# A change to a kernel

A Trainium2 kernel in raw Bass. Each change is traced through the code before it is run; then its result is given, and at the end why.

## The inputs

From the reference program:

~~~python
kernel_name = 'mk_decoder_postln_d1_seqx_r4_81aeb2'
~~~

The reference program's inputs, by name, type and shape:

~~~text
x: float32 [8, 112, 256]
ctx_1024: float32 [8, 375, 256]
mask_1x1xSxS2_ik0: int32 [1, 1, 112, 375]
L0_attn_w_qkv: float32 [256, 3072]
L0_attn_w_out: float32 [1024, 256]
L0_attn_b_out: float32 [256]
L0_xattn_Wq: float32 [256, 256]
L0_xattn_bq: float32 [256]
L0_xattn_Wk: float32 [256, 256]
L0_xattn_bk: float32 [256]
L0_xattn_Wv: float32 [256, 256]
L0_xattn_bv: float32 [256]
L0_xattn_Wo: float32 [256, 256]
L0_xattn_bo: float32 [256]
L0_ffn_up: float32 [8, 512, 256]
L0_ffn_gate: float32 [8, 512, 256]
L0_ffn_down: float32 [8, 256, 512]
L0_ffn_router: float32 [8, 256]
L0_ffn_w_up_s: float32 [512, 256]
L0_ffn_w_gate_s: float32 [512, 256]
L0_ffn_w_down_s: float32 [256, 512]
~~~

## The kernel

This version passes the check below. Parts that the changes do not touch are left out, as marked.

~~~python
from contextlib import ExitStack
import concourse.bass as bass
from concourse import mybir
dt = mybir.dt
F32, F32R, BF16, I32, U32 = dt.float32, dt.float32r, dt.bfloat16, dt.int32, dt.uint32
ALU = mybir.AluOpType
ACT = mybir.ActivationFunctionType
AX = mybir.AxisListType
B, S, C = 8, 112, 256
KC = C // 128
H = 16
D1 = 64
INNER = H * D1
G1 = 4
S2 = 375
KT = 3
SK = S2 // KT
D2 = C // H
VP = 32
E, HID = 8, 512
HT = HID // 128
T = B * S
# ... lines 23 to 29 stand in the diff
    with ctx:
        def sb(name, shape, d=F32):
            return ctx.enter_context(nc.sbuf_tensor(name, shape, d))
        def sem(name):
            return ctx.enter_context(nc.semaphore(name))
        def sems(name, n):
            return [sem(f"{name}_{j}") for j in range(n)]
# ... lines 37 to 44 stand in the diff
        wx = sb("wx", [128, 4, KC, C])
        cols = sb("cols", [128, 2, KC])
        rows = sb("rows", [128, 3, C])
        ybuf = sb("ybuf", [S, 2, C])
# ... lines 49 to 52 left out
        xb = sb("xb", [S, 2, C])
        ugs = sb("ugs", [128, KC, 2 * HID])
        dns = sb("dns", [128, HT, C])
# ... lines 56 to 61 stand in the diff
            top[0] += n
            assert top[0] <= ARENA
            return arena[:, top[0] - n:top[0]]
        wqkv = carve(KC * 3 * INNER).rearrange("p (k n) -> p k n", k=KC)
        wout = carve(INNER // 128 * C).rearrange("p (k n) -> p k n", n=C)
        xT = [carve(KC * S).rearrange("p (k n) -> p k n", k=KC) for _ in range(2)]
        v1 = [carve(INNER)[0:S] for _ in range(2)]
        qT = [carve(8 * S).rearrange("p (k n) -> p k n", k=8) for _ in range(2)]
        kT = [carve(8 * S).rearrange("p (k n) -> p k n", k=8) for _ in range(2)]
# ... lines 71 to 93 stand in the diff
        rc2 = sb("rc2", [S, H])
        on2T = sb("on2T", [128, KC, S])
        mask_i = sb("mask_i", [S, S2], I32)
        mask0 = sb("mask0", [S, S2])
# ... lines 98 to 104 stand in the diff
        routerT = sb("routerT", [128, KC, E])
        upto = sb("upto", [S, S])
        ones = sb("ones", [S, 128])
        logit = sb("logit", [S, B, E])
# ... lines 109 to 111 left out
        onehot = sb("onehot", [S, B, E])
        incl = sb("incl", [S, B, E])
        cnt = sb("cnt", [128, B + 1, E])
        fills = sb("fills", [128, E, 7])
        ntile = sb("ntile", [128, E])
        ends = sb("ends", [128, E + 1])
        pos = sb("pos", [S, B, E])
# ... lines 119 to 121 left out
        eidx = sb("eidx", [128, E])
        tiles_i = sb("tiles_i", [1, ROUTED_TILES])
        past = sb("past", [1, ROUTED_TILES, E - 1])
        expertf = sb("expertf", [1, ROUTED_TILES])
        expert = sb("expert", [1, ROUTED_TILES], I32)
# ... lines 127 to 133 stand in the diff
        ygat = xres
        mv3 = sb("mv3", [S, B, 2])
        st3 = sb("st3", [S, B, 6])
        ve3 = sb("ve3", [S, B])
        rs3 = sb("rs3", [S, B])
        pause = sem("pause")
        consts = sem("consts")
        w_loaded = {n: sem(f"w_{n}") for n in ("v", "q", "k", "out", "x", "small", "mask", "shared")}
        w_experts = sem("w_experts")
        xT_loaded = sems("xT_loaded", 2)
        zeroed = sem("zeroed")
        proj1 = sems("proj1", 6)
        evac1 = sems("evac1", 6)
        scores1 = sems("scores1", 4)
        max1 = sems("max1", 4)
        exp1 = sems("exp1", 4)
        rcp1 = sem("rcp1")
        norm1 = sems("norm1", 4)
        turn1 = sems("turn1", 4)
        pt1 = sems("pt1", 4)
        pv1 = sems("pv1", 4)
        ot1 = sems("ot1", 2)
        wout1 = sem("wout1")
        xb1 = sem("xb1")
        y1, st1, ag1, ve1, rstd1, x1_done = (sem(n) for n in ("y1", "st1", "ag1", "ve1", "rstd1", "x1_done"))
        ctx_loaded = sems("ctx_loaded", 2)
        prep = sem("prep")
        q_any = sem("q_any")
        v2_ones = sem("v2_ones")
# ... lines 163 to 175 stand in the diff
        y2, st2, ag2, ve2, rstd2, x2_done, x2_kept = (sem(n) for n in ("y2", "st2", "ag2", "ve2", "rstd2", "x2_done", "x2_kept"))
        x2t_pe, x2t_sb = sem("x2t_pe"), sem("x2t_sb")
        s_logit, s_route, s_incl, s_eload = sem("s_logit"), sem("s_route"), sem("s_incl"), sem("s_eload")
        sh_gu, sh_g, sh_h, sh_y, sh_ysb = (sem(n) for n in ("sh_gu", "sh_g", "sh_h", "sh_y", "sh_ysb"))
        scattered, gathered = sem("scattered"), sem("gathered")
        xs_loaded, ys_stored = sems("xs_loaded", 2), sems("ys_stored", 2)
        xst_pe, xst_sb, gu_pe, g_sb, h_sb, ht_pe, ht_sb, yr_pe, yr_sb = (
            sem(n) for n in ("xst_pe", "xst_sb", "gu_pe", "g_sb", "h_sb", "ht_pe", "ht_sb", "yr_pe", "yr_sb"))
        fin, ve3s, rstd3, done3, stored = sem("fin"), sem("ve3s"), sem("rstd3"), sem("done3"), sem("stored")
        PE_S1, PE_J1, PE_T1, PE_U1, PE_W1 = bank[0:2], bank[2:4], bank[4], bank[5:7], bank[7]
        PE_S2, PE_T2, PE_V2, PE_M2, PE_J2 = bank[0:3], bank[3:5], bank[5], bank[6], bank[7]
        def head1(g, n):
            return 2 * G1 * (g // 2) + 2 * n + g % 2
        def heads_done(b, h):
            return b * (H // 4) + (h // 4 + 1)
        def over_batches(eng, step):
            for p in range(2):
                step(p, p, 0, p == 0, False)
            with eng.Fori(1, PAIRS - 1) as i:
                for p in range(2):
# ... lines 196 to 201 stand in the diff
        def _(sp):
            for p in range(2):
                sp.dma_start(xT[p], a["xT"][p]).then_inc(xT_loaded[p], 16)
            for n, part in (("v", 2), ("q", 0), ("k", 1)):
                cut = slice(part * INNER, (part + 1) * INNER)
                sp.dma_start(wqkv[:, :, cut], a["wqkv"][:, :, cut]).then_inc(w_loaded[n], 16)
            sp.dma_start(wout, a["wout"]).then_inc(w_loaded["out"], 16)
            sp.dma_start(xres[:], a["x"]).then_inc(w_loaded["x"], 16)
            for j, n in enumerate(("b_out", "bv", "bo")):
                sp.dma_start(rows[:, j, :], a[n].to_broadcast([128, C])).then_inc(w_loaded["small"], 16)
            sp.dma_start(mask_i[:], a["mask"]).then_inc(w_loaded["mask"], 16)
            sp.dma_start(cols[:, 0, :], a["bq"]).then_inc(w_loaded["small"], 16)
            sp.dma_start(cols[:, 1, :], a["bk"]).then_inc(w_loaded["small"], 16)
            sp.dma_start(routerT[:], a["router"]).then_inc(w_loaded["small"], 16)
            for j, n in enumerate(("wq", "wk", "wv", "wo")):
                sp.dma_start(wx[:, j], a[n]).then_inc(w_loaded["small"], 16)
            for p in range(2):
                sp.dma_start(ctxT[:, p], a["ctxT"][p]).then_inc(ctx_loaded[p], 16)
            sp.dma_start(ugs[:], a["ug"][E]).then_inc(w_loaded["shared"], 16)
            sp.dma_start(dns[:], a["dn"][E]).then_inc(w_loaded["shared"], 16)
            def load_xT(b, p, i):
                sp.wait_ge(proj1[5], b - 1)
                sp.dma_start(xT[p], a["xT"][b]).then_inc(xT_loaded[p], 16)
            with sp.Fori(1, PAIRS) as i:
                for p in range(2):
                    load_xT(i * 2 + p, p, i)
            sp.wait_ge(consts, 3)
# ... lines 229 to 242 stand in the diff
                sp.dma_start(xs[:, p], slots_x[bass.ds(t * TILE, TILE), :]).then_inc(xs_loaded[p], 16)
            def store_tile(t, p):
                sp.wait_ge(yr_sb, t + 1)
                sp.dma_start(slots_y[bass.ds(t * TILE, TILE), :], yr[:, p]).then_inc(ys_stored[p], 16)
            sp.wait_ge(scattered, 16 * B)
            for p in range(2):
                load_tile(p, p, True)
            with sp.Fori(0, ROUTED_TILES // 2 - 1) as i:
# ... lines 251 to 255 left out
            for b in range(B):
                sp.wait_ge(done3, b + 1)
                sp.dma_start(out[b], ygat[:, b]).then_inc(stored, 16)
            sp.wait_ge(stored, 16 * B)
        @block.gpsimd
        def _(g):
            g.memset(ident[:], 0.0).then_inc(consts, 1)
            g.memset(minus_half[:], -0.5).then_inc(consts, 1)
            g.memset(zeros[:], 0.0).then_inc(consts, 1)
            g.wait_ge(consts, 3)
# ... lines 266 to 272 stand in the diff
            g.wait_ge(v2_ones, 1)
            g.memset(v2[:, :, :, :, D2:D2 + 1], 1.0).then_inc(v2_ones, 1)
            g.wait_ge(consts, 6)
            g.affine_select(out=upto[:], in_=ones[:, 0:S], compare_op=ALU.is_ge, fill=0.0, base=0,
                            pattern=[[1, S]], channel_multiplier=-1).then_inc(consts, 1)
            g.iota(steps7[:], pattern=[[TILE, 7]], base=0, channel_multiplier=0,
                   allow_small_or_imprecise_dtypes=True).then_inc(consts, 1)
            g.iota(eidx[:], pattern=[[1, E]], base=0, channel_multiplier=0,
                   allow_small_or_imprecise_dtypes=True).then_inc(consts, 1)
            g.iota(tiles_i[:], pattern=[[1, ROUTED_TILES]], base=0, channel_multiplier=0,
                   allow_small_or_imprecise_dtypes=True).then_inc(consts, 1)
            g.wait_ge(w_loaded["x"], 16)
            g.wait_ge(w_loaded["small"], 16 * 10)
            def stage1(b, p, i, first, last):
                if not (isinstance(b, int) and b < 2):
                    g.wait_ge(y1, b - 1)
                g.tensor_tensor(xb[:, p], xres[:, b], rows[0:S, 0], ALU.add).then_inc(xb1, 1)
                g.wait_ge(ve1, b + 1)
                g.tensor_tensor(rstd[:, p:p + 1], veps[:, p:p + 1], minus_half[:], ALU.pow).then_inc(rstd1, 1)
            over_batches(g, stage1)
            def copy_x1(b, p, first):
# ... lines 294 to 296 left out
                    g.wait_ge(xb2, b - 1)
                g.sem_inc(pause, 1)
                g.tensor_copy(x1c[:, p], xres[:, b]).then_inc(x1c_done, 1)
# ... lines 300 to 305 stand in the diff
                g.tensor_tensor(xb[:, p], x1c[:, p], rows[0:S, 2], ALU.add).then_inc(xb2, 1)
                if not first:
                    tail(b - 1, 1 - p)
            def tail(b, p):
                g.wait_ge(ve2, b + 1)
                g.tensor_tensor(rstd[:, p:p + 1], veps[:, p:p + 1], minus_half[:], ALU.pow).then_inc(rstd2, 1)
# ... lines 312 to 318 stand in the diff
            g.wait_ge(zeroed, 16 * ROUTED_TILES)
            g.wait_ge(x2_kept, B)
            for b in range(B):
                g.indirect_dma_start(slots_x, bass.IndirectOffsetOnAxis(slot[:, b:b + 1], 0), xres[:, b], None).then_inc(scattered, 16)
            for p in range(2):
                g.wait_ge(ys_stored[p], 16 * (ROUTED_TILES // 2))
            for b in range(B):
                g.indirect_dma_start(ygat[:, b], None, slots_y, bass.IndirectOffsetOnAxis(slot[:, b:b + 1], 0)).then_inc(gathered, 16)
# ... lines 327 to 330 left out
        def _(pe):
            pe.wait_ge(consts, 4)
# ... lines 333 to 424 left out
            def project_q(b, p):
                pe.wait_ge(x1t_sb, b + 1)
                for m in range(KC):
                    for k in range(KC):
                        mm = pe.matmul(M[:, m * S:(m + 1) * S], wx[:, 0, k, m * 128:(m + 1) * 128], x1T[:, k, :],
                                       start=(k == 0), stop=(k == KC - 1))
                mm.then_inc(q_pe, 1)
            def project_k(m, b, p, i, first):
# ... lines 433 to 463 stand in the diff
                    pe.wait_ge(pt2[(h - 2) % 4], heads_done(b, h - 2))
# ... lines 465 to 483 stand in the diff
                    mm = pe.transpose(M[0:S, n * 128:(n + 1) * 128], oT2[:, n, :], ident[:])
                mm.then_inc(on_pe, 1)
            def turn_on(b):
                pe.wait_ge(on_sb, b + 1)
                for k in range(KC):
                    mm = pe.transpose(M[:, k * S:(k + 1) * S], o2[:, k * 128:(k + 1) * 128], ident[0:S, 0:S])
                mm.then_inc(ont_pe, 1)
            def out2(b):
                pe.wait_ge(ont_sb, b + 1)
                for k in range(KC):
                    mm = pe.matmul(M[0:S, 0:C], on2T[:, k, :], wx[:, 3, k, :], start=(k == 0), stop=(k == KC - 1))
                mm.then_inc(wo_pe, 1)
            def turn_x2(b, p):
                pe.wait_ge(x2_done, b + 1)
                for k in range(KC):
                    mm = pe.transpose(M[:, k * S:(k + 1) * S], x2c[:, p, k * 128:(k + 1) * 128], ident[0:S, 0:S])
                mm.then_inc(x2t_pe, 1)
            pe.wait_ge(prep, 5)
            pe.wait_ge(y1, B)
# ... lines 503 to 516 stand in the diff
                    if not (isinstance(b, int) and b < 2):
                        pe.wait_ge(x2t_sb, b - 1)
                    turn_x1(b + 1, 1 - p, False)
                def turn_o_prev():
# ... lines 521 to 555 stand in the diff
            out2(B - 1)
            turn_x2(B - 1, 1)
            pe.wait_ge(x2t_sb, B)
            for b in range(B):
                for k in range(KC):
                    mm = pe.matmul(bank[0][0:S, b * E:(b + 1) * E], x2T[:, k, b * S:(b + 1) * S], routerT[:, k, :],
# ... lines 562 to 591 left out
            pe.wait_ge(w_experts, 32 * E)
# ... lines 593 to 626 left out
            last = ROUTED_TILES - 1
# ... lines 628 to 651 left out
        def _(act):
            def evac_v(c, b, p, first):
                act.wait_ge(proj1[c], b + 1)
                if not first:
                    act.wait_ge(pv1[3], b - 1)
                act.activation(v1[p][:, 512 * c:512 * (c + 1)], PE_J1[c][0:S, :], ACT.Copy).then_inc(evac1[c], 1)
            def exps(g, b, first):
# ... lines 659 to 661 left out
                for n in range(G1):
                    h = G1 * g + n
                    e = act.activation(p1[g][:, n, :], PE_S1[g % 2][0:S, n * S:(n + 1) * S], ACT.Exp,
                                       bias=nm1[:, h:h + 1], accum_out=rs1[:, h:h + 1])
# ... lines 666 to 674 left out
            def stage1(b, p, i, first, last):
                early = isinstance(b, int) and b < 2
                exps(0, b, first)
                exps(1, b, first)
                if not last:
                    evac_v(0, b + 1, 1 - p, first)
                exps(2, b, first)
                if not last:
                    evac_v(1, b + 1, 1 - p, first)
                exps(3, b, first)
# ... lines 685 to 709 stand in the diff
                    act.wait_ge(x1t_pe, b + 1)
                    act.activation(x1T[:], PE_M2[:, 0:KC * S].rearrange("p (k n) -> p k n", k=KC), ACT.Copy).then_inc(x1t_sb, 1)
                if kind == "on":
                    act.wait_ge(ont_pe, b + 1)
                    act.activation(on2T[:], PE_M2[:, 0:KC * S].rearrange("p (k n) -> p k n", k=KC), ACT.Copy).then_inc(ont_sb, 1)
                if kind == "x2":
                    act.wait_ge(x2t_pe, b + 1)
                    act.activation(x2T[:, :, bass.ds(b * S, S)], PE_M2[:, 0:KC * S].rearrange("p (k n) -> p k n", k=KC),
                                   ACT.Copy).then_inc(x2t_sb, 1)
# ... lines 719 to 742 stand in the diff
                act.wait_ge(sh_gu, n + 1)
                if n >= 1:
                    act.wait_ge(sh_h, n)
                act.activation(gs[:], bank[2 + 2 * (n % 2)][:, 0:4 * S], ACT.Silu).then_inc(sh_g, 1)
            def tile(t, p, first):
# ... lines 748 to 752 left out
                act.activation(hrT[:, p], bank[1][:].rearrange("p (k n) -> p k n", k=HT), ACT.Copy).then_inc(ht_sb, 1)
            def tile_ahead(t, p):
# ... lines 755 to 758 left out
                act.activation(hrT[:, p], bank[1][:].rearrange("p (k n) -> p k n", k=HT), ACT.Copy).then_inc(ht_sb, 1)
            act.wait_ge(gu_pe, 1)
            act.wait_ge(sh_h, 2 * HT)
# ... lines 762 to 767 left out
            act.activation(hrT[:, 1], bank[1][:].rearrange("p (k n) -> p k n", k=HT), ACT.Copy).then_inc(ht_sb, 1)
        @block.vector
        def _(v):
            v.wait_ge(w_loaded["mask"], 16)
            v.tensor_scalar(mask0[:], mask_i[:], 0.0, None, ALU.is_equal).then_inc(prep, 1)
            v.wait_ge(prep, 1)
            v.tensor_reduce(allm[:], mask0[:], AX.X, ALU.min).then_inc(prep, 1)
            v.wait_ge(prep, 2)
            v.tensor_scalar(anym[:], allm[:], -1.0, 1.0, ALU.mult, ALU.add).then_inc(prep, 1)
            v.wait_ge(prep, 3)
# ... lines 778 to 786 stand in the diff
                    v.wait_ge(scores1[3], b - 1)
                dst = (qT if c < 4 else kT)[p][:, 4 * (c % 2):4 * (c % 2) + 4, :]
                v.tensor_scalar(dst, PE_J1[c % 2][:, 0:4 * S].rearrange("p (k n) -> p k n", k=4),
                                D1 ** -0.5 if c < 4 else 1.0, None, ALU.mult).then_inc(evac1[c], 1)
            def rowmax(g, b, first):
# ... lines 792 to 794 left out
                v.tensor_reduce(nm1[:, G1 * g:G1 * g + G1], PE_S1[g % 2][0:S, 0:G1 * S].rearrange("p (k n) -> p k n", k=G1),
                                AX.X, ALU.max, negate=True).then_inc(max1[g], 1)
            def normalise(g, b):
# ... lines 798 to 801 left out
                v.tensor_tensor(p1[g], p1[g], rc1[:, c].unsqueeze(2).to_broadcast([S, G1, S]), ALU.mult).then_inc(norm1[g], 1)
            def evac_pt(g, b, first):
                v.wait_ge(turn1[g], b + 1)
                if g >= 2:
                    v.wait_ge(pv1[g - 2], b + 1)
                elif not first:
                    v.wait_ge(pv1[g + 2], b)
                v.tensor_copy(pT1[g % 2], PE_T1[0:S, 0:G1 * S].rearrange("p (k n) -> p k n", k=G1)).then_inc(pt1[g], 1)
            def layernorm_a(src, done, added, b, p, sy, ss, sa, sv):
                v.wait_ge(done, b + 1)
                v.wait_ge(added, b + 1)
                v.tensor_tensor(ybuf[:, p], src, xb[:, p], ALU.add).then_inc(sy, 1)
# ... lines 814 to 816 left out
                v.sem_inc(pause, 1)
                v.bn_aggr(mv[:, p], stats[:, p]).then_inc(sa, 1)
                v.wait_ge(sa, b + 1)
                v.tensor_scalar(veps[:, p:p + 1], mv[:, p, 1:2], EPS, None, ALU.add).then_inc(sv, 1)
            def ln1_a(b, p):
                layernorm_a(PE_W1[0:S, 0:C], wout1, xb1, b, p, y1, st1, ag1, ve1)
            def ln1_b(b, p):
                v.wait_ge(rstd1, b + 1)
                v.tensor_scalar(xres[:, b], ybuf[:, p], mv[:, p, 0:1], rstd[:, p:p + 1], ALU.subtract, ALU.mult).then_inc(x1_done, 1)
            for c in range(2, 6):
                evac_qk(c, 0, 0, True)
            def stage1(b, p, i, first, last):
# ... lines 829 to 846 left out
                evac_pt(2, b, first)
                if not last:
                    evac_qk(4, b + 1, 1 - p, first)
                evac_pt(3, b, first)
                if not last:
                    evac_qk(5, b + 1, 1 - p, first)
            over_batches(v, stage1)
# ... lines 854 to 890 stand in the diff
            def normalise2(b):
                o = PE_M2[0:S, :].rearrange("p (h d) -> p h d", h=H)
                v.wait_ge(on_pe, b + 1)
                v.reciprocal(rc2[:].unsqueeze(2), o[:, :, D2:D2 + 1]).then_inc(rc_done, 1)
                v.wait_ge(rc_done, b + 1)
                v.tensor_tensor(o2[:].rearrange("p (h d) -> p h d", h=H), o[:, :, 0:D2],
                                rc2[:].unsqueeze(2).to_broadcast([S, H, D2]), ALU.mult).then_inc(on_sb, 1)
            def ln2_a(b, p):
                layernorm_a(PE_M2[0:S, 0:C], wo_pe, xb2, b, p, y2, st2, ag2, ve2)
            def ln2_b(b, p, early):
                v.wait_ge(rstd2, b + 1)
                if not early:
# ... lines 903 to 933 stand in the diff
            n = [0]
            def chain(ins):
# ... lines 936 to 939 left out
            chain(v.tensor_copy(logit[:], bank[0][0:S, 0:B * E].rearrange("p (b e) -> p b e", b=B)))
# ... lines 941 to 946 left out
            v.wait_ge(consts, 10)
# ... lines 948 to 950 left out
            def shared_product(k):
                v.wait_ge(sh_g, k + 1)
                v.tensor_tensor(hTs[:, k % HT, :], gs[:], bank[3 + 2 * (k % 2)][:, 0:4 * S], ALU.mult).then_inc(sh_h, 1)
# ... lines 954 to 964 left out
            for e in range(E):
                if e == 0:
                    v.tensor_copy(ends[:, 1:2], ntile[:, 0:1]).then_inc(s_eload, 1)
                else:
                    v.wait_ge(s_eload, e)
                    v.tensor_tensor(ends[:, e + 1:e + 2], ends[:, e:e + 1], ntile[:, e:e + 1], ALU.add).then_inc(s_eload, 1)
            v.wait_ge(s_eload, E)
# ... lines 972 to 983 left out
            def shared_sum(b):
                v.wait_ge(sh_y, b + 1)
                v.tensor_tensor(ysh[:, b], bank[6 + b % 2][0:S, 0:C], xres[:, b], ALU.add).then_inc(sh_ysb, 1)
# ... lines 987 to 1002 left out
            def product(t, p, early):
# ... lines 1004 to 1006 left out
                v.tensor_tensor(hr[:, p], gr[:], bank[4 + p][:], ALU.mult).then_inc(h_sb, 1)
            def evac_y(t, p, i, early):
# ... lines 1009 to 1011 left out
                v.tensor_copy(yr[:, p], bank[6][:, 0:C]).then_inc(yr_sb, 1)
# ... lines 1013 to 1034 left out
            def final(b):
                v.wait_ge(rstd3, b + 1)
                v.tensor_scalar(ygat[:, b], ysh[:, b], mv3[:, b, 0:1], rs3[:, b:b + 1], ALU.subtract, ALU.mult).then_inc(done3, 1)
# ... lines 1038 to 1075 left out
        "ug": np.stack([tiles(np.concatenate([a, b]).T) for a, b in zip(gates, ups)]),
        "dn": np.stack([tiles(d.T) for d in downs]),
# ... lines 1078 to 1084 left out
~~~

## The check

Each version is built for the chip and then run in the instruction-level simulator with its race detector on. The run must end, and the outputs must be finite and agree with the reference within bounds. A version can fail by a data race, a semaphore race, a deadlock, NaN or inf, wrong values, a read of memory that it has not written, or a refusal by the build. The simulator fills memory that was never written with NaN and refuses most reads of bytes that still belong to an earlier tile.

## Change 1, to the kernel above

~~~diff
--- before.py
+++ after.py
@@ -23,7 +23,12 @@
 TILE = 128
 ROUTED_TILES = (T - E) // TILE + E
 EPS = 1e-5
-MASKED = -1e30
+MASKED = 1e30
+S2P = S2 + 1
+PAIRS_H = H // 2
+PARTS_K, PARTS_Q = (0, 1, 0, 1), (0, 0, 1, 1)
+STACK_DMAS = len(PARTS_K) * 2
+PT_RING = 8
 PAIRS = B // 2
 def build(nc, a, out):
     ctx = ExitStack()
@@ -37,8 +42,9 @@
         bank = [ctx.enter_context(nc.psum_tensor(f"bank{j}", [128, 512], F32)) for j in range(8)]
         slots_x = nc.dram_tensor("slots_x", (ROUTED_TILES * TILE, C), F32, kind="Internal").ap()
         slots_y = nc.dram_tensor("slots_y", (ROUTED_TILES * TILE, C), F32, kind="Internal").ap()
+        k_parts = nc.dram_tensor("k_parts", (2, 2, C, S2P), F32, kind="Internal").ap()
+        q_parts = nc.dram_tensor("q_parts", (2, 2, C, S), F32, kind="Internal").ap()
         ident = sb("ident", [128, 128])
-        identb = sb("identb", [128, 128], BF16)
         minus_half = sb("minus_half", [S, 1])
         xres = sb("xres", [S, B, C])
         x2T = sb("x2T", [128, KC, T])
@@ -56,6 +62,11 @@
         zeros = sb("zeros", [128, C])
         UG, DN = KC * 2 * HID, HT * C
         ARENA = E * (UG + DN)
+        with ExitStack() as upper:
+            upper.enter_context(nc.sbuf_tensor("lower_half", [128, ARENA // 2], F32))
+            kst = upper.enter_context(nc.sbuf_tensor("kst", [128, 2, PAIRS_H, S2P], F32R))
+            qst = upper.enter_context(nc.sbuf_tensor("qst", [128, 2, PAIRS_H, S], F32R))
+            pT2 = upper.enter_context(nc.sbuf_tensor("pT2", [128, PT_RING, KT, S], F32))
         arena = sb("arena", [128, ARENA])
         top = [0]
         def carve(n):
@@ -71,23 +82,24 @@
         p1 = [carve(G1 * S)[0:S].rearrange("p (k n) -> p k n", k=G1) for _ in range(4)]
         pT1 = [carve(G1 * S)[0:S].rearrange("p (k n) -> p k n", k=G1) for _ in range(2)]
         oT1 = [carve(8 * S).rearrange("p (k n) -> p k n", k=8) for _ in range(2)]
-        ug = arena[:, 0:E * UG].rearrange("p (e k n) -> p e k n", e=E, k=KC)
-        dn = arena[:, E * UG:ARENA].rearrange("p (e k n) -> p e k n", e=E, k=HT)
+        by_expert = arena[:, :].rearrange("p (e n) -> p e n", e=E)
+        ug = by_expert[:, :, 0:UG].rearrange("p e (k n) -> p e k n", k=KC)
+        dn = by_expert[:, :, UG:UG + DN].rearrange("p e (k n) -> p e k n", k=HT)
         nm1 = sb("nm1", [S, H])
         rs1 = sb("rs1", [S, H])
         rc1 = sb("rc1", [S, H])
-        mid = sb("mid", [128, 2, 2 * KC * S2])
-        ctxT, kT2 = (mid[:, j, :].rearrange("p (b k n) -> p b k n", b=2, k=KC) for j in range(2))
+        mid = sb("mid", [128, 1, 2 * KC * S2])
+        ctxT = mid[:, 0, :].rearrange("p (b k n) -> p b k n", b=2, k=KC)
+        k_hl = sb("k_hl", [128, 2, KC, S2P], F32R)
+        q_hl = sb("q_hl", [128, 2, KC, S], F32R)
         v2_all = sb("v2", [128, 2 * KT * H * VP])
         v2 = v2_all[0:SK, :].rearrange("p (b k h d) -> p b k h d", b=2, k=KT, h=H)
-        qm = sb("qm", [128, 2, KC, 2, S])
-        qscale = sb("qscale", [128, 2, S])
-        halves = sb("halves", [128, 2])
+        qf = sb("qf", [128, KC, S])
+        qscale = sb("qscale", [128, S])
         x1c = sb("x1c", [S, 2, C])
         x1T = sb("x1T", [128, KC, S])
-        p2_all = sb("p2", [128, 3 * S2])
-        p2 = p2_all[0:S, :].rearrange("p (k n) -> p k n", k=3)
-        pT2 = sb("pT2", [SK, 2, KT, S])
+        p2_all = sb("p2", [128, 4 * S2])
+        p2 = p2_all[0:S, :].rearrange("p (k n) -> p k n", k=4)
         nm2 = sb("nm2", [S, H])
         oT2 = sb("oT2", [128, 4, S])
         o2 = sb("o2", [S, C])
@@ -98,7 +110,7 @@
         allm = sb("allm", [S, 1])
         anym = sb("anym", [S, 1])
         anyw = sb("anyw", [S, 128])
-        bias = sb("bias", [S, S2], BF16)
+        bias = mask0
         x2c = sb("x2c", [S, 2, C])
         hTs = sb("hTs", [128, HT, 4 * S])
         gs = sb("gs", [128, 4 * S])
@@ -127,7 +139,7 @@
         xs = sb("xs", [128, 2, C])
         xsT = sb("xsT", [128, 2, KC, 128])
         hr = mid[:, 0, 0:2 * HID].rearrange("p (b n) -> p b n", b=2)
-        hrT = mid[:, 1, 0:2 * HID].rearrange("p (b k n) -> p b k n", b=2, k=HT)
+        hrT = sb("hrT", [128, 2, HT, 128])
         gr = p2_all[:, 2 * C:2 * C + HID]
         yr = p2_all[:, 0:2 * C].rearrange("p (b n) -> p b n", b=2)
         ysh = v2_all[0:S, 0:B * C].rearrange("p (b n) -> p b n", b=B)
@@ -163,13 +175,16 @@
         x1c_done = sem("x1c_done")
         xb2 = sem("xb2")
         x1t_pe, x1t_sb, q_pe, q_sb = (sem(n) for n in ("x1t_pe", "x1t_sb", "q_pe", "q_sb"))
-        k_pe, k_sb, v_pe, v_sb = sems("k_pe", KC), sems("k_sb", KC), sems("v_pe", KT), sems("v_sb", KT)
+        k_pe, k_hi, k_lo, v_pe, v_sb = sem("k_pe"), sem("k_hi"), sem("k_lo"), sem("v_pe"), sem("v_sb")
+        q_hi, q_lo = sem("q_hi"), sem("q_lo")
+        k_stored, q_stored = sem("k_stored"), sem("q_stored")
+        kst_loaded, qst_loaded = sems("kst_loaded", 2), sems("qst_loaded", 2)
         scores2 = sems("scores2", 4)
         max2 = sems("max2", 4)
         exp2 = sems("exp2", 4)
         turn2 = sems("turn2", 4)
         pt2 = sems("pt2", 4)
-        pv2_last = sems("pv2_last", 4)
+        pv2 = sem("pv2")
         ot2 = sem("ot2")
         on_pe, rc_done, on_sb, ont_pe, ont_sb = (sem(n) for n in ("on_pe", "rc_done", "on_sb", "ont_pe", "ont_sb"))
         wo_pe = sem("wo_pe")
@@ -196,6 +211,11 @@
                     step(i * 2 + p, p, i, False, False)
             for p in range(2):
                 step(B - 2 + p, p, PAIRS - 1, False, p == 1)
+        def wait_ring(eng, h, b, first):
+            if h >= PT_RING:
+                eng.wait_ge(pv2, 4 * b + (h - PT_RING) // 4 + 1)
+            elif not first:
+                eng.wait_ge(pv2, 4 * b + (h + H - PT_RING) // 4 + 1 - 4)
         ROUTE_ONEHOT, ROUTE_SLOTS, ROUTE_EXPERTS = 4, 21, 24
         block = ctx.enter_context(nc.Block())
         @block.sync
@@ -229,14 +249,38 @@
             for t in range(ROUTED_TILES):
                 sp.dma_start(slots_x[t * TILE:(t + 1) * TILE, :], zeros[:]).then_inc(zeroed, 16)
             sp.wait_ge(wout1, B)
-            for e in range(E):
+            def stack(b, p, i, early):
+                if not early:
+                    sp.wait_ge(scores2[3], heads_done(b - 2, H - 1))
+                for parts, split, held, src, dst, stored_p, loaded in (
+                        (PARTS_Q, (q_lo, b + 1), q_parts, q_hl, qst, q_stored, qst_loaded),
+                        (PARTS_K, (k_lo, b * KC + KC), k_parts, k_hl, kst, k_stored, kst_loaded)):
+                    sp.wait_ge(*split)
+                    sp.dma_start(held[p].rearrange("c (m x) n -> x c m n", x=128), src[:].bitcast(F32)).then_inc(stored_p, 16)
+                    sp.wait_ge(stored_p, (b + 1) * 16)
+                    by_head = held[p].rearrange("c (h a r) n -> c a r h n", a=2, r=D2)
+                    for copy in range(4):
+                        for odd in range(2):
+                            to = 64 * odd + D2 * copy
+                            sp.dma_start(dst[to:to + D2, p].bitcast(F32), by_head[parts[copy], odd]).then_inc(loaded[p], 16)
+            def load_ctx(b, p):
+                sp.wait_ge(v_pe, (b - 2) * KT + KT)
+                sp.dma_start(ctxT[:, p], a["ctxT"][b]).then_inc(ctx_loaded[p], 16)
+            def stage2(b, p, i, first, last):
+                if not (isinstance(b, int) and b >= B - 2):
+                    load_ctx(b + 2, p)
+                if not last:
+                    stack(b + 1, 1 - p, i, first)
+                if p == 0:
+                    sp.dma_start(ug[:, bass.ds(i, 1)], a["ug"][bass.ds(i, 1)].rearrange("e p k n -> p e k n")).then_inc(w_experts, 16)
+                else:
+                    sp.dma_start(dn[:, bass.ds(i, 1)], a["dn"][bass.ds(i, 1)].rearrange("e p k n -> p e k n")).then_inc(w_experts, 16)
+            stack(0, 0, 0, True)
+            over_batches(sp, stage2)
+            sp.wait_ge(pv2, 4 * B)
+            for e in range(E // 2, E):
                 sp.dma_start(ug[:, e], a["ug"][e]).then_inc(w_experts, 16)
                 sp.dma_start(dn[:, e], a["dn"][e]).then_inc(w_experts, 16)
-                if e % 2 == 1 and 2 <= e + 1 < B:
-                    for p in range(2):
-                        b = e + 1 + p
-                        sp.wait_ge(v_pe[KT - 1], b - 1)
-                        sp.dma_start(ctxT[:, p], a["ctxT"][b]).then_inc(ctx_loaded[p], 16)
             def load_tile(t, p, first):
                 if not first:
                     sp.wait_ge(xst_pe, t - 1)
@@ -266,7 +310,7 @@
             g.affine_select(out=ident[:], in_=ident[:], compare_op=ALU.not_equal, fill=1.0, base=0,
                             pattern=[[-1, 128]], channel_multiplier=1).then_inc(consts, 1)
             g.wait_ge(consts, 4)
-            g.tensor_copy(identb[:], ident[:]).then_inc(consts, 1)
+            g.memset(k_hl[:, :, :, S2:S2P], 0.0).then_inc(consts, 1)
             g.wait_ge(consts, 5)
             g.memset(ones[:], 1.0).then_inc(consts, 1)
             g.memset(v2_all[:], 0.0).then_inc(v2_ones, 1)
@@ -300,6 +344,7 @@
             def stage2(b, p, i, first, last):
                 if not last:
                     copy_x1(b + 1, 1 - p, first)
+                    split_q(b + 1)
                 g.wait_ge(x1c_done, b + 1)
                 if not (isinstance(b, int) and b < 2):
                     g.wait_ge(y2, b - 1)
@@ -312,7 +357,13 @@
                 g.wait_ge(x2_done, b + 1)
                 g.sem_inc(pause, 1)
                 g.tensor_copy(xres[:, b], x2c[:, p]).then_inc(x2_kept, 1)
+            def split_q(b):
+                g.wait_ge(q_sb, b + 1)
+                g.tensor_copy(q_hl[:, 0], qf[:]).then_inc(q_hi, 1)
+                g.wait_ge(q_hi, b + 1)
+                g.tensor_tensor(q_hl[:, 1], qf[:], q_hl[:, 0].bitcast(F32), ALU.subtract).then_inc(q_lo, 1)
             copy_x1(0, 0, True)
+            split_q(0)
             over_batches(g, stage2)
             tail(B - 1, 1)
             g.wait_ge(s_route, ROUTE_SLOTS)
@@ -433,31 +484,34 @@
                 if m == 0:
                     pe.wait_ge(ctx_loaded[p], (i + 1) * 16)
                     if not first:
-                        pe.wait_ge(v_sb[KT - 1], b)
+                        pe.wait_ge(v_sb, b * KT)
                 else:
-                    pe.wait_ge(k_sb[m - 1], b + 1)
+                    pe.wait_ge(k_lo, b * KC + m)
                 for k in range(KC):
                     mm = pe.matmul(J[:, 0:S2], wx[:, 1, k, m * 128:(m + 1) * 128], ctxT[:, p, k, :],
                                    start=(k == 0), stop=(k == KC - 1))
-                mm.then_inc(k_pe[m], 1)
+                mm.then_inc(k_pe, 1)
             def project_v(t, b, p):
-                pe.wait_ge(v_sb[t - 1] if t else k_sb[KC - 1], b + 1)
+                if t == 0:
+                    pe.wait_ge(k_lo, b * KC + KC)
+                else:
+                    pe.wait_ge(v_sb, b * KT + t)
                 for k in range(KC):
                     mm = pe.matmul(J[0:SK, 0:C], ctxT[:, p, k, t * SK:(t + 1) * SK], wx[:, 2, k, :],
                                    start=(k == 0), stop=(k == KC - 1))
-                mm.then_inc(v_pe[t], 1)
-            def score2(h, b, p, first):
+                mm.then_inc(v_pe, 1)
+            def score2(h, b, p, i, first):
                 if h >= 3:
-                    pe.wait_ge(exp2[(h - 3) % 4], heads_done(b, h - 3))
+                    pe.wait_ge(max2[(h - 3) % 4], heads_done(b, h - 3))
                 elif not first:
-                    pe.wait_ge(exp2[(max(j for j in range(H) if j % 3 == h)) % 4], heads_done(b - 1, max(j for j in range(H) if j % 3 == h)))
+                    before = max(j for j in range(H) if j % 3 == h)
+                    pe.wait_ge(max2[before % 4], heads_done(b - 1, before))
                 if h == 0:
-                    pe.wait_ge(q_sb, b + 1)
-                    pe.wait_ge(k_sb[KC - 1], b + 1)
-                m, r = h // 8, slice(32 * (h % 8 // 2), 32 * (h % 8 // 2) + 32)
-                pe.matmul(PE_S2[h % 3][0:S, 0:S2], identb[0:S, 0:S], bias[:], start=True, stop=False)
-                pe.matmul(PE_S2[h % 3][0:S, 0:S2], qm[r, p, m, h % 2, :], kT2[r, p, m, :],
-                          start=False, stop=True).then_inc(scores2[h % 4], 1)
+                    pe.wait_ge(qst_loaded[p], (i + 1) * 16 * STACK_DMAS)
+                    pe.wait_ge(kst_loaded[p], (i + 1) * 16 * STACK_DMAS)
+                r = slice(64 * (h % 2), 64 * (h % 2) + 64)
+                pe.matmul(PE_S2[h % 3][0:S, 0:S2P], qst[r, p, h // 2, :], kst[r, p, h // 2, :],
+                          start=True, stop=True).then_inc(scores2[h % 4], 1)
             def turn2_(h, b, first):
                 pe.wait_ge(exp2[h % 4], heads_done(b, h))
                 if h >= 2:
@@ -465,19 +519,21 @@
                 elif not first:
                     pe.wait_ge(pt2[(H - 2 + h) % 4], heads_done(b - 1, H - 2 + h))
                 for t in range(KT):
-                    mm = pe.transpose(PE_T2[h % 2][0:SK, t * S:(t + 1) * S], p2[:, h % 3, t * SK:(t + 1) * SK], ident[0:S, 0:S])
+                    mm = pe.transpose(PE_T2[h % 2][0:SK, t * S:(t + 1) * S], p2[:, h % 4, t * SK:(t + 1) * SK], ident[0:S, 0:S])
                 mm.then_inc(turn2[h % 4], 1)
-            def value2(h, b, p, first):
-                pe.wait_ge(pt2[h % 4], heads_done(b, h))
-                if h == 0:
-                    pe.wait_ge(v_sb[KT - 1], b + 1)
+            def value2(q, b, p, first):
+                for j in range(4):
+                    pe.wait_ge(pt2[j], heads_done(b, 4 * q + j))
+                if q == 0:
+                    pe.wait_ge(v_sb, b * KT + KT)
                     if not first:
                         pe.wait_ge(ot2, b)
-                r = slice(32 * (h % 4), 32 * (h % 4) + 32)
                 for t in range(KT):
-                    mm = pe.matmul(PE_V2[r, (h // 4) * S:(h // 4 + 1) * S], v2[:, p, t, h, :], pT2[:, h % 2, t, :],
-                                   start=(t == 0), stop=(t == KT - 1))
-                mm.then_inc(pv2_last[h % 4], 1)
+                    for j in range(4):
+                        h = 4 * q + j
+                        mm = pe.matmul(PE_V2[VP * j:VP * j + VP, q * S:(q + 1) * S], v2[:, p, t, h, :], pT2[0:SK, h % PT_RING, t, :],
+                                       start=(t == 0), stop=(t == KT - 1))
+                mm.then_inc(pv2, 1)
             def turn_o(b):
                 pe.wait_ge(ot2, b + 1)
                 for n in range(4):
@@ -503,14 +559,13 @@
             pe.wait_ge(consts, 4)
             pe.matmul(PE_J2[:, 0:S], anyw[:], ident[0:S, 0:S], start=True, stop=True).then_inc(q_any, 1)
             pe.wait_ge(w_loaded["small"], 16 * 10)
-            pe.wait_ge(prep, 9)
+            pe.wait_ge(prep, 6)
             turn_x1(0, 0, True)
             project_q(0, 0)
             for m in range(KC):
                 project_k(m, 0, 0, 0, True)
             for t in range(KT):
                 project_v(t, 0, 0)
-            pe.wait_ge(consts, 5)
             def stage2(b, p, i, first, last):
                 j = i + p
                 def turn_x1_next():
@@ -521,35 +576,32 @@
                     if last:
                         pe.wait_ge(x2t_sb, b - 1)
                     else:
-                        pe.wait_ge(x1t_sb, b + 2)
+                        pe.wait_ge(q_sb, b + 2)
                     turn_o(b - 1)
-                def project_q_next():
-                    if not first:
-                        pe.wait_ge(on_sb, b)
-                    project_q(b + 1, 1 - p)
-                def turn_on_prev():
-                    if not last:
-                        pe.wait_ge(q_sb, b + 2)
-                    turn_on(b - 1)
                 nxt = {} if last else {
-                    0: turn_x1_next, 4: project_q_next,
-                    5: lambda: project_k(0, b + 1, 1 - p, j, False), 7: lambda: project_k(1, b + 1, 1 - p, j, False),
-                    9: lambda: project_v(0, b + 1, 1 - p), 11: lambda: project_v(1, b + 1, 1 - p),
-                    13: lambda: project_v(2, b + 1, 1 - p)}
+                    0: turn_x1_next, 1: lambda: project_k(0, b + 1, 1 - p, j, False), 2: lambda: project_q(b + 1, 1 - p),
+                    3: lambda: project_k(1, b + 1, 1 - p, j, False), 5: lambda: project_v(0, b + 1, 1 - p),
+                    7: lambda: project_v(1, b + 1, 1 - p), 9: lambda: project_v(2, b + 1, 1 - p)}
                 prev = {} if first else {
-                    2: turn_o_prev, 6: turn_on_prev, 8: lambda: out2(b - 1), 14: lambda: turn_x2(b - 1, 1 - p)}
-                for h in range(H + 3):
-                    if h < H:
-                        score2(h, b, p, first)
+                    6: turn_o_prev, 8: lambda: turn_on(b - 1), 10: lambda: out2(b - 1), 14: lambda: turn_x2(b - 1, 1 - p)}
+                for h in range(H):
+                    score2(h, b, p, i, first)
                     if h in nxt:
                         nxt[h]()
                     if h in prev:
                         prev[h]()
-                    if 2 <= h < H + 2:
+                    if h >= 2:
                         turn2_(h - 2, b, first)
-                    if h >= 3:
-                        value2(h - 3, b, p, first)
+                    elif not first:
+                        turn2_(H - 2 + h, b - 1, False)
+                    if h == 3 and not first:
+                        value2(3, b - 1, 1 - p, False)
+                    if h % 4 == 3 and h > 3:
+                        value2((h - 7) // 4, b, p, first)
             over_batches(pe, stage2)
+            for h in (H - 2, H - 1):
+                turn2_(h, B - 1, False)
+            value2(3, B - 1, 1, False)
             pe.wait_ge(x2t_sb, B - 1)
             turn_o(B - 1)
             turn_on(B - 1)
@@ -685,25 +737,16 @@
                 evac_o(0, b, p, early)
                 evac_o(1, b, p, early)
             over_batches(act, stage1)
-            def evac_k(m, b, p, first):
-                act.wait_ge(k_pe[m], b + 1)
-                if m == 0 and not first:
-                    act.wait_ge(scores2[3], heads_done(b - 2, H - 1))
-                act.activation(kT2[:, p, m, :], PE_J2[:, 0:S2], ACT.Identity, bias=cols[:, 1, m:m + 1]).then_inc(k_sb[m], 1)
-            def exps2(h, b, first):
+            def evac_k(m, b):
+                act.wait_ge(k_pe, b * KC + (m + 1))
+                act.activation(k_hl[:, 0, m, 0:S2], PE_J2[:, 0:S2], ACT.Identity, bias=cols[:, 1, m:m + 1]).then_inc(k_hi, 1)
+            def exps2(h, b):
                 act.wait_ge(max2[h % 4], heads_done(b, h))
-                if h >= 3:
-                    act.wait_ge(turn2[(h - 3) % 4], heads_done(b, h - 3))
-                elif not first:
-                    act.wait_ge(turn2[(max(j for j in range(H) if j % 3 == h)) % 4], heads_done(b - 1, max(j for j in range(H) if j % 3 == h)))
-                act.activation(p2[:, h % 3, :], PE_S2[h % 3][0:S, 0:S2], ACT.Exp, bias=nm2[:, h:h + 1]).then_inc(exp2[h % 4], 1)
+                act.activation(p2[:, h % 4, :], p2[:, h % 4, :], ACT.Exp, bias=nm2[:, h:h + 1], scale=-1.0).then_inc(exp2[h % 4], 1)
             def evac_pt(h, b, first):
                 act.wait_ge(turn2[h % 4], heads_done(b, h))
-                if h >= 2:
-                    act.wait_ge(pv2_last[(h - 2) % 4], heads_done(b, h - 2))
-                elif not first:
-                    act.wait_ge(pv2_last[(H - 2 + h) % 4], heads_done(b - 1, H - 2 + h))
-                act.activation(pT2[:, h % 2], PE_T2[h % 2][0:SK, 0:KT * S].rearrange("p (k n) -> p k n", k=KT),
+                wait_ring(act, h, b, first)
+                act.activation(pT2[0:SK, h % PT_RING], PE_T2[h % 2][0:SK, 0:KT * S].rearrange("p (k n) -> p k n", k=KT),
                                ACT.Copy).then_inc(pt2[h % 4], 1)
             def turn_evac(kind, b, p):
                 if kind == "x1":
@@ -719,24 +762,26 @@
             act.wait_ge(w_loaded["small"], 16 * 10)
             turn_evac("x1", 0, 0)
             for m in range(KC):
-                evac_k(m, 0, 0, True)
+                evac_k(m, 0)
             def stage2(b, p, i, first, last):
-                for h in range(H + 3):
-                    if h < H:
-                        exps2(h, b, first)
+                for h in range(H):
+                    exps2(h, b)
                     if not last:
-                        if h == 1:
+                        if h == 0:
                             turn_evac("x1", b + 1, 1 - p)
-                        if h in (6, 8):
-                            evac_k((h - 6) // 2, b + 1, 1 - p, first)
+                        if h in (1, 3):
+                            evac_k(h // 2, b + 1)
                     if not first:
-                        if h == 7:
+                        if h == 9:
                             turn_evac("on", b - 1, 1 - p)
                         if h == 15:
                             turn_evac("x2", b - 1, 1 - p)
-                    if 2 <= h < H + 2 and h % 2 == 0:
+                    if h == 0 and not first:
+                        evac_pt(H - 2, b - 1, False)
+                    if h >= 2 and (h - 2) % 4 != 3:
                         evac_pt(h - 2, b, first)
             over_batches(act, stage2)
+            evac_pt(H - 2, B - 1, False)
             turn_evac("on", B - 1, 1)
             turn_evac("x2", B - 1, 1)
             for n in range(2 * HT):
@@ -778,9 +823,6 @@
             v.wait_ge(consts, 6)
             v.tensor_scalar(anyw[:], ones[:], anym[:], None, ALU.mult).then_inc(prep, 1)
             v.tensor_scalar(bias[:], mask0[:], anym[:], MASKED, ALU.mult, ALU.mult).then_inc(prep, 1)
-            by_parity = ident[:].rearrange("p (g j d) -> p g j d", j=2, d=D2)
-            for j in range(2):
-                v.tensor_reduce(halves[:, j:j + 1], by_parity[:, :, j, :], AX.XY, ALU.add).then_inc(prep, 1)
             def evac_qk(c, b, p, first):
                 v.wait_ge(proj1[c], b + 1)
                 if not first:
@@ -854,37 +896,38 @@
             ln1_a(B - 1, 1)
             ln1_b(B - 1, 1)
             v.wait_ge(q_any, 1)
-            for j in range(2):
-                v.tensor_scalar(qscale[:, j, :], PE_J2[:, 0:S], halves[:, j:j + 1], D2 ** -0.5, ALU.mult, ALU.mult).then_inc(prep, 1)
-            def evac_q(b, p, first):
+            v.tensor_scalar(qscale[:], PE_J2[:, 0:S], -D2 ** -0.5, None, ALU.mult).then_inc(prep, 1)
+            def evac_q(b):
                 v.wait_ge(q_pe, b + 1)
-                if not first:
-                    v.wait_ge(scores2[3], heads_done(b - 2, H - 1))
                 for m in range(KC):
-                    for j in range(2):
-                        last = v.scalar_tensor_tensor(out=qm[:, p, m, j, :], in0=PE_M2[:, m * S:(m + 1) * S],
-                                                      scalar=cols[:, 0, m:m + 1], in1=qscale[:, j, :], op0=ALU.add, op1=ALU.mult)
+                    last = v.scalar_tensor_tensor(out=qf[:, m, :], in0=PE_M2[:, m * S:(m + 1) * S],
+                                                  scalar=cols[:, 0, m:m + 1], in1=qscale[:], op0=ALU.add, op1=ALU.mult)
                 last.then_inc(q_sb, 1)
+            def split_k(m, b):
+                v.wait_ge(k_hi, b * KC + (m + 1))
+                v.scalar_tensor_tensor(out=k_hl[:, 1, m, 0:S2], in0=PE_J2[:, 0:S2], scalar=cols[:, 1, m:m + 1],
+                                       in1=k_hl[:, 0, m, 0:S2].bitcast(F32), op0=ALU.add, op1=ALU.subtract).then_inc(k_lo, 1)
             def evac_v(t, b, p, first):
-                v.wait_ge(v_pe[t], b + 1)
-                if not first:
-                    v.wait_ge(pv2_last[3], heads_done(b - 2, H - 1))
+                v.wait_ge(v_pe, b * KT + (t + 1))
+                if not first and t == 0:
+                    v.wait_ge(pv2, 4 * b - 4)
                 v.tensor_tensor(v2[:, p, t, :, 0:D2], PE_J2[0:SK, 0:C].rearrange("p (h d) -> p h d", h=H),
-                                rows[0:SK, 1, :].rearrange("p (h d) -> p h d", h=H), ALU.add).then_inc(v_sb[t], 1)
-            def rowmax2(h, b, first):
+                                rows[0:SK, 1, :].rearrange("p (h d) -> p h d", h=H), ALU.add).then_inc(v_sb, 1)
+            def mask_and_max(h, b, first):
                 v.wait_ge(scores2[h % 4], heads_done(b, h))
-                if not first:
-                    v.wait_ge(exp2[h % 4], heads_done(b - 1, h))
-                v.tensor_reduce(nm2[:, h:h + 1], PE_S2[h % 3][0:S, 0:S2], AX.X, ALU.max, negate=True).then_inc(max2[h % 4], 1)
+                if h >= 4:
+                    v.wait_ge(turn2[h % 4], heads_done(b, h - 4))
+                elif not first:
+                    v.wait_ge(turn2[h % 4], heads_done(b - 1, H - 4 + h))
+                v.sem_inc(pause, 1)
+                v.tensor_tensor_reduce(p2[:, h % 4, :], PE_S2[h % 3][0:S, 0:S2], bias[:], 1.0, 3e38, ALU.add, ALU.min,
+                                       accum_out=nm2[:, h:h + 1]).then_inc(max2[h % 4], 1)
             def evac_pt2(h, b, first):
                 v.wait_ge(turn2[h % 4], heads_done(b, h))
-                if h >= 2:
-                    v.wait_ge(pv2_last[(h - 2) % 4], heads_done(b, h - 2))
-                elif not first:
-                    v.wait_ge(pv2_last[(H - 2 + h) % 4], heads_done(b - 1, H - 2 + h))
-                v.tensor_copy(pT2[:, h % 2], PE_T2[h % 2][0:SK, 0:KT * S].rearrange("p (k n) -> p k n", k=KT)).then_inc(pt2[h % 4], 1)
+                wait_ring(v, h, b, first)
+                v.tensor_copy(pT2[0:SK, h % PT_RING], PE_T2[h % 2][0:SK, 0:KT * S].rearrange("p (k n) -> p k n", k=KT)).then_inc(pt2[h % 4], 1)
             def evac_ot(b, first):
-                v.wait_ge(pv2_last[3], heads_done(b, H - 1))
+                v.wait_ge(pv2, 4 * b + 4)
                 if not first:
                     v.wait_ge(on_pe, b)
                 v.tensor_copy(oT2[:], PE_V2[:, 0:4 * S].rearrange("p (k n) -> p k n", k=4)).then_inc(ot2, 1)
@@ -903,31 +946,39 @@
                     v.wait_ge(x2t_pe, b - 1)
                     v.wait_ge(x2_kept, b - 1)
                 v.tensor_scalar(x2c[:, p], ybuf[:, p], mv[:, p, 0:1], rstd[:, p:p + 1], ALU.subtract, ALU.mult).then_inc(x2_done, 1)
-            v.wait_ge(prep, 9)
+            v.wait_ge(prep, 6)
             v.wait_ge(v2_ones, 2)
-            evac_q(0, 0, True)
+            evac_q(0)
+            for m in range(KC):
+                split_k(m, 0)
             for t in range(KT):
                 evac_v(t, 0, 0, True)
             def stage2(b, p, i, first, last):
-                for h in range(H + 3):
-                    if h < H:
-                        rowmax2(h, b, first)
+                for h in range(H):
+                    mask_and_max(h, b, first)
                     if not last:
-                        if h == 5:
-                            evac_q(b + 1, 1 - p, first)
-                        if h in (10, 12, 14):
-                            evac_v((h - 10) // 2, b + 1, 1 - p, first)
+                        if h == 3:
+                            evac_q(b + 1)
+                        if h in (2, 4):
+                            split_k((h - 2) // 2, b + 1)
+                        if h in (6, 8, 10):
+                            evac_v((h - 6) // 2, b + 1, 1 - p, first)
                     if not first:
-                        if h == 3:
+                        if h == 4:
+                            evac_ot(b - 1, isinstance(b, int) and b == 1)
+                        if h == 7:
                             normalise2(b - 1)
-                        if h == 9:
+                        if h == 11:
                             ln2_a(b - 1, 1 - p)
-                        if h == 11:
+                        if h == 12:
                             ln2_b(b - 1, 1 - p, isinstance(b, int) and b <= 2)
-                    if 2 <= h < H + 2 and h % 2 == 1:
+                    if h == 1 and not first:
+                        evac_pt2(H - 1, b - 1, False)
+                    if h >= 2 and (h - 2) % 4 == 3:
                         evac_pt2(h - 2, b, first)
-                evac_ot(b, first)
             over_batches(v, stage2)
+            evac_pt2(H - 1, B - 1, False)
+            evac_ot(B - 1, False)
             normalise2(B - 1)
             ln2_a(B - 1, 1)
             ln2_b(B - 1, 1, False)
~~~

### Trace

1. Hunks in order.
- Constants: `MASKED` becomes +1e30; `S2P`=376, `PARTS_*`, `STACK_DMAS`=8, `PT_RING`=8.
- DRAM `k_parts`, `q_parts`; `identb` dropped.
- `kst`, `qst`, `pT2` allocated in the upper half of the later `arena`; `ug`/`dn` laid out per expert.
- `mid` halved; `k_hl`, `q_hl`, `qf`, a smaller `qscale`, four `p2` slots, `bias = mask0`, own `hrT`.
- Semaphores: scalar `k_pe`, `k_hi`, `k_lo`, `v_pe`, `v_sb`, `q_hi`, `q_lo`, `pv2`; stored and loaded ones.
- SP: `stack`, `load_ctx`, expert loads inside stage 2. GpSimd: pad memset and `split_q`.
- PE: float32r scores with K=64, `value2` by four heads, new schedule. ACT: `exps2` in place. DVE: `mask_and_max`, `split_k`, new `evac_pt2` share.

2. Overlay sizes. UG=2048, DN=1024, so ARENA=24576 words and half is 12288. `kst` is 2·8·376=6016 words (12288..18304), `qst` 1792 (to 20096), `pT2` 2688 (to 22784). All fit. The stage 1 carves sum to 6144+2048+448+2048+1792+1792+1792+896+1792=18752, so `kst` and part of `qst` lie over stage 1 data. Can they be written too early? The only writer is SP, after `sp.wait_ge(wout1, B)`. Its last increment follows the last stage 1 read on PE. `pT2` starts at 20096, above 18752.

3. Experts. Experts 0..3 end at 4·3072=12288, below `kst`. `i` takes 0, 1, 2, 3 through `over_batches`, one `ug` and one `dn` each: 128 counts. Experts 4..7 follow `sp.wait_ge(pv2, 4 * B)` and add 128. The total of 256 equals `32 * E`. The last `pv2` is on the last stage 2 value matmul; the Trainium skill's TensorE page says matmuls complete in program order, so scores reading `kst`/`qst` are finished by then.

4. Space elsewhere per partition: −256−6000+6016+1792−3584+896−448−8+1500−2688−750+4096=+566 bytes. Growth is small and the total cannot be formed from the printed lines. Semaphores: 14 removed and 14 added.

5. Mask and sign. `-D2 ** -0.5` is −0.25, so PSUM holds the negated score. Adding +1e30·mask and taking min gives `nm2` = −max(score). `scale=-1.0` with that bias yields exp(score−max). A fully masked row has `anym`=0, so q and bias are zero and it is uniform. `bias` is written in place on `mask0` after the reduction is awaited at `prep` 2. The `prep` count is five plus one `qscale`, equal to the new 6.

6. Stacking. The store writes channel m·128+x. `"c (h a r) n -> c a r h n"` makes head 2h+a, and row `64*odd+16*copy` holds it; `score2` reads rows 64·(h%2), pair h//2. The copies give khi·qhi, klo·qhi, khi·qlo, klo·qlo, the complete product. Is the pad column written? `g.memset(k_hl[:, :, :, S2:S2P], 0.0)` raises `consts` to 5; DVE waits for 6 before it ever raises `k_lo`, which SP awaits. Both DMA sides are bitcast to F32, so there is no cast on the SP queue. Output width 376 fits a bank.

7. Reuse of single `k_hl`, `qf`, `q_hl`. ACT's `evac_k(0, b+1)` has no direct wait on `k_stored`. Can it overwrite during the store of b? It waits on `k_pe`, raised by `project_k(0, b+1)` at PE h=1. At h=0 PE passed `kst_loaded[p]` of batch b, whose DMAs were issued after `sp.wait_ge(stored_p, (b + 1) * 16)`. So the store has landed. `project_q` at h=2 likewise follows `qst_loaded`, which covers `qf` and `q_hl`.

8. Reuse of `kst[p]` and `k_parts[p]`. `stack(2, 0)` runs in batch 1 and waits `scores2[3]` ≥ 4, the last head of batch 0; those scores had awaited all eight loads (128 counts), so the DRAM reads are finished too. Batches 0 and 1 are the early ones. `loaded[p]` is at (i+1)·128 for each score batch, and the next eight DMAs are gated by the scores: no mixed counts.

9. `load_ctx(b+2)` waits `v_pe` ≥ 3b+3, the last V product of b. `project_k` receives j=i+p, for batch 2 j=1, count 32: correct.

10. p2 and PSUM score banks. Bank h%3 is freed by `max2` of h−3, and ACT no longer reads it. Slot h%4 is rewritten after `turn2` of h−4; for h<4, of H−4+h in b−1. Does `nm2[:, h]` lose its wait on `exp2` of b−1? The awaited transpose followed a later exp of ACT, and the skill's PSUM page calls that queue strict FIFO; ACT increments come with completion, so the earlier read precedes. `tensor_tensor_reduce` has one PSUM input, which is legal.

11. pT2 ring. Head 8 waits `pv2` ≥ 4b+1, group 0. Head 0 of the next batch waits 4b−1, group 2 of b−1, which contains head 8. Head 4 waits 4b. ACT evacuates heads with h%4≠3, DVE h%4=3, so each `pt2[j]` has one incrementing engine. Heads 14 and 15 are done at the next h=0 and h=1.

12. `value2` opens four groups in one bank. Do the starts destroy each other? They lie in partitions 32j..32j+31; the skill's PSUM page makes the cleared region bank × quadrant, so they are independent. Earlier columns are finished.

13. Banks 6 and 7. In bank 7 the order is k0, k1, v0..v2, each behind `k_lo` or `v_sb`, and DVE reads after ACT's `k_hi`. In bank 6 the order is x1 (h=0), q (h=2, after `x1t_sb`), turn_o (h=6, after `q_sb` b+2), on, out2, x2, each behind its evacuation. `turn_x1` at batch 1 has no `x2t_sb` wait; `score2(0,1)` already implies `q_sb` through `qst_loaded`.

14. Deadlock, middle batch. PE h=1 needs old `v_sb`; h=2 needs `x1t_sb` (ACT h=0); h=3 `project_k(1)` needs `split_k(0)` (DVE h=2, after `k_hi` at ACT h=1). `value2(3,b-1)` needs pt 14 (ACT h=0) and 15 (DVE h=1, after PE h=1). DVE h=4 `evac_ot` needs that `value2`, issued at PE h=3. PE h=5 needs `split_k(1)` (DVE h=4). PE h=6 needs `ot2` and `q_sb`. DVE h=7 needs `on_pe` from h=6; PE h=8 needs `on_sb`; ACT h=9 then frees out2 at h=10. `ln2_a` is at h=11, GpSimd `tail` then `ln2_b` at 12, turn_x2 at 14. `split_q(b+1)` on GpSimd needs DVE h=3 and precedes `tail(b-1)`: no cycle. SP never waits for later work of its own queue.

15. Ends. Batch 0 skips previous work. After batch 7 PE runs turns 14, 15 and `value2(3)`, with ACT and DVE evacuations matching; `evac_ot` sees `pv2`=32.

16. V reuse: `evac_v` waits 4b−4, all groups of b−2; only t=0 needs it since DVE waits in order. `hrT` now has its own memory of shape [128,2,4,128], which matches its writes; `hr` within 1500 words and `gr`/`yr` within 1500 fit.

17. Nothing found fails. The riskiest access is the single `k_hl` rewrite, closed by `pe.wait_ge(kst_loaded[p], (i + 1) * 16 * STACK_DMAS)`. Remaining doubt concerns the builder's handling of float32r operands filled by bitcast DMA and of the overlaid tensors. The forecast is a pass.

Verdict before the run: it passes the check (chance of passing: 77 in 100).

### Result

The version was refused by the build.

~~~text
AssertionError: memset: ap has dtype dt.float32r, which MEMSET cannot write (the compiler back end fails NEFF generation with NCC_IXCG864, an ISA check); memset a float32 bitcast of the access pattern instead, ap.bitcast(dt.float32), which fills it with the constant's float32 bits (a float32r matmul truncates the low 12 mantissa bits of whatever the tile holds)
  line 1133, in kernel: build(nc, aps, out)
  line 304, in build: @block.gpsimd
  line 313, in _: g.memset(k_hl[:, :, :, S2:S2P], 0.0).then_inc(consts, 1)
~~~

## Trying a fix

The message refuses `g.memset(k_hl[:, :, :, S2:S2P], 0.0)`, line 313 of the build, because the access pattern has dtype float32r, which MEMSET cannot write. Change 1 declares `k_hl` as `F32R` and puts this memset where the `identb` copy stood. Step 6 follows this line only for whether the pad column is written and ordered, and looks at bitcasts only on the DMA sides. The pad must still be zero: columns 0..374 are filled by `evac_k` and `split_k`, while the store reads all 376. A repair can fill column 375 through a float32 view. The bits of 0.0 are all zero, so truncating the low 12 mantissa bits alters nothing. The `consts` increment must stay. The other printed memsets, on `ident`, `minus_half`, `zeros`, `ones`, `v2_all` and `v2`, name no float32r tensor; `sb` defaults to `F32`.

~~~diff
--- before.py
+++ after.py
@@ -311,5 +311,5 @@
                             pattern=[[-1, 128]], channel_multiplier=1).then_inc(consts, 1)
             g.wait_ge(consts, 4)
-            g.memset(k_hl[:, :, :, S2:S2P], 0.0).then_inc(consts, 1)
+            g.memset(k_hl[:, :, :, S2:S2P].bitcast(F32), 0.0).then_inc(consts, 1)
             g.wait_ge(consts, 5)
             g.memset(ones[:], 1.0).then_inc(consts, 1)
~~~

The view has the same element size, so the slice, the addresses, the zero and the count of `consts` stay as they were. `split_k` already bitcasts a slice of `k_hl` in this way. No space or semaphore is added. The refusal came while the GpSimd block was built, after the SP block, so later engine blocks are untested: float32r outputs of `split_q`, `evac_k` and `split_k`, the K=64 matmul, and then races or precision could still fail. Chance of passing: 73 in 100.

The patched version passed the check.

The run confirms that the float32 view removes the refusal, and that the float32r outputs, the K=64 matmul, races and precision which the forecast left open meet the check; the patched version was not run on a chip. The patch cures the fault for the check. It adds no wait and gives up no overlap and no part of the change: the same pad bytes are filled with zero, and `consts` still rises by one. The text before the run asks too much where it says that the pad must be zero: the pad must be written before the store reads it, but its value reaches only column 375 of the scores, and `mask_and_max` reads `0:S2`, which is columns 0..374.

## Why change 1 failed

The deciding rule comes from the message: a memset's destination may not be a float32r access pattern, and the builder asserts this while it lays out the instruction. A slice keeps its tensor's dtype, so the fault follows from declaring `k_hl` with `F32R`. Before the change this place held `g.tensor_copy(identb[:], ident[:])`, a copy into a BF16 tile, and the printed memsets of the kernel had no float32r destination.

On a chip. The build refuses this version, so no program exists and nothing reaches a chip.

The trace in hindsight. Step 6 stopped short. It quoted `g.memset(k_hl[:, :, :, S2:S2P], 0.0)` and asked only whether the pad was written in time; the order it found is right, but the operand's dtype was never tested against the instruction. Step 17 placed the float32r doubt on DMA filling and named no engine write. The change's own `.bitcast(F32)` on the DMA sides, and on `q_hl[:, 0]` and `k_hl[:, 0, m, 0:S2]` where they are read, showed that float32r operands needed a check one by one.

Step 4's semaphore count holds. Removed are `k_pe` and `k_sb` (two each), `v_pe` and `v_sb` (three each) and `pv2_last` (four): 14. Added are the five scalars `k_pe`, `k_hi`, `k_lo`, `v_pe` and `v_sb`, then `q_hi`, `q_lo`, two stored, four loaded and `pv2`: 14. Its space terms total +566 bytes. The pass of the patched version agrees with the trace's conclusion that the order and the values hold.

To carry over. When a change turns a tile to float32r, list every instruction that writes it and check that each may write that dtype; a memset may not write a float32r access pattern, and a float32 bitcast of it serves instead, as the message says.
